# A change to a kernel

A Trainium2 kernel in raw Bass. Each change is traced through the code before it is run; then its result is given, and at the end why.

## The inputs

From the reference program:

~~~python
kernel_name = 'mk_conv_attn_hybrid_d2_conv_nchw256_r4_57004c'
~~~

The reference program's inputs, by name, type and shape:

~~~text
x: float32 [8, 64, 56, 56]
L0_conv_weight: float32 [64, 576]
L1_attn_Wq: float32 [64, 64]
L1_attn_bq: float32 [64]
L1_attn_Wk: float32 [64, 64]
L1_attn_bk: float32 [64]
L1_attn_Wv: float32 [64, 64]
L1_attn_bv: float32 [64]
L1_ffn_gate_w: float32 [64, 16]
L1_ffn_gate_b: float32 [16]
L1_ffn_w1: float32 [16, 64, 128]
L1_ffn_w2: float32 [16, 64, 128]
L1_ffn_w3: float32 [16, 128, 64]
~~~

## The kernel

This version passes the check below. Parts that the changes do not touch are left out, as marked.

~~~python
import concourse.bass as bass
from concourse import mybir
from contextlib import ExitStack
f32 = mybir.dt.float32
f32r = mybir.dt.float32r
i32 = mybir.dt.int32
u32 = mybir.dt.uint32
ALU = mybir.AluOpType
ACT = mybir.ActivationFunctionType
AX = mybir.AxisListType
BATCHES, CHANNELS, SIDE = 8, 64, 56
TOKENS = SIDE * SIDE
ROWS = 8
CHUNK = ROWS * SIDE
CHUNKS = TOKENS // CHUNK
ALL = BATCHES * CHUNKS
TILE = 112
PER = CHUNK // TILE
TILES = TOKENS // TILE
PAD = SIDE + 2
TAPS = 9
EXPERTS, HIDDEN, TOP = 16, 128, 2
SLOTS = 128
SORTED_MOST = TOP * TOKENS // SLOTS + EXPERTS - 1
SLICE = -(-SORTED_MOST // CHUNKS)
PAIRS = SLICE // 2
SORTED_TILES = SLICE * CHUNKS
DIGIT = EXPERTS.bit_length() - 1
LAST_PAIRS = -(-(SORTED_MOST - SLICE * (CHUNKS - 1)) // 2)
ALL_PAIRS = PAIRS * (CHUNKS - 1) + LAST_PAIRS
FX_PARTS = ((0, 3), (3, PAIRS))
OCOLS = CHANNELS + 1
GN_EPS, LN_EPS = 1e-5, 1e-5
ONE = 1
ZEROS = 16 * CHUNKS
assert SLICE % 2 == 0 and TOKENS % CHUNK == 0 and 0 < LAST_PAIRS <= FX_PARTS[0][1]
LAG = {"pre": -CHUNKS, "post": 1, "scatter": 1 + CHUNKS, "experts": 1 + 2 * CHUNKS, "combine": 1 + 3 * CHUNKS}
STEPS = [(2, "post", "attended"), (2, "pre", "normed"), (3, "post", "residual"), (3, "post", "norm2"),
         (3, "scatter", "rows"), (4, "held", "hold"), (4, "pre", "conv"), (4, "pre", "convolved"), (5, "post", "apply2"),
         (6, "post", "turned2"), (7, "pre", "tokens"), (8, "pre", "norm1"),
         (9, "post", "gate"), (10, "post", "picked"), (11, "post", "gate_exp"), (11, "pre", "apply1"),
         (12, "post", "gates"), (13, "pre", "turned"), (19, "combine", "combine"), (21, "combine", "combined"), (23, "stats", "stats"),
         (24, "stats", "mean"), (25, "stats", "deviation"), (26, "stats", "variance"), (27, "stats", "scale")]
EXPERT_STEPS = sorted(
    (at + 5 * g, order, name, g) for g in range(PAIRS) for at, order, name in
    ((1, 1, "fx"), (1, 2, "fx_low"), (3, 3, "hidden"), (3, 4, "gated"), (5, 0, "turn"), (7, 2, "down")))
EXPERT_STEPS_ALONE = sorted(
    (at + 4 * g, order, name, g) for g in range(PAIRS) for at, order, name in
    ((0, 0, "fx"), (0, 1, "fx_low"), (3, 0, "hidden"), (3, 1, "gated"), (5, 0, "turn"), (8, 1, "down")))
NEXT_QUERIES = 0
KEYS = slice(1, CHANNELS)
MAX_FROM, MAX_TO = 2, 25
GROUP = 4
Z_AFTER = 0
PROBS = 8
def wait_apart(engine, sem, value):
    engine.wait_ge(sem, value)
    engine.nop(nofuse=True)
class Link:
    def __init__(self, engine, sem, start):
        self.engine, self.sem, self.start, self.count = engine, sem, start, 0
    def __call__(self, instruction, apart=False):
        instruction.then_inc(self.sem, 1)
        self.count += 1
        (wait_apart if apart else type(self.engine).wait_ge)(self.engine, self.sem, ONE + self.start + self.count)
class At:
    def __init__(self, u, c):
        self.u, self.c, self.static = u, c, isinstance(c, int)
        self.n = CHUNKS * u + c
        self.attends = 0 <= u < BATCHES
        self.ahead = self.attends and not (u == BATCHES - 1 and self.static and c == CHUNKS - 1)
        self.next_u = u + 1 if self.static and c == CHUNKS - 1 else u
        self.next_c = 0 if self.static and c == CHUNKS - 1 else c + 1
    def index(self, stage):
        first = CHUNKS * self.u - LAG[stage] + (self.c if self.static else 1)
        last = first if self.static else first + CHUNKS - 3
        if last < 0:
            return 0
        if first >= ALL:
            return ALL
        return CHUNKS * self.u - LAG[stage] + self.c
    def active(self, stage):
        if stage == "held":
            return self.attends
        if stage == "stats":
            return 0 <= self.u + 2 < BATCHES
        first = CHUNKS * self.u - LAG[stage] + (self.c if self.static else 1)
        return 0 <= first < ALL
    def batch(self, stage):
        return (CHUNKS * self.u - LAG[stage] + (self.c if self.static else 1)) // CHUNKS
    def pair_count(self):
        return LAST_PAIRS if self.static and self.chunk("experts") == CHUNKS - 1 else PAIRS
    def pairs_before(self):
        index = self.index("experts")
        if isinstance(index, int):
            return index // CHUNKS * ALL_PAIRS + index % CHUNKS * PAIRS
        return self.batch("experts") * ALL_PAIRS + self.chunk("experts") * PAIRS
    def chunk(self, stage):
        return self.index(stage) - CHUNKS * self.batch(stage)
def iterations(engine, body):
    for u in range(-2, BATCHES + 4):
        if u == -2:
            body(At(u, CHUNKS - 1))
        elif u < BATCHES + 3:
            for c in range(CHUNKS):
                body(At(u, c))
        else:
            body(At(u, 0))
def build(nc, x, conv_w, wq, bq, wk, bk, wv, bv, gate_w, gate_b, w1, w2, w3, out):
    def scratch(name, shape):
        return nc.dram_tensor(name, shape, f32, kind="Internal").ap()
# ... lines 112 to 117 left out
    with ctx:
        def sb(name, shape, dt=f32):
            return ctx.enter_context(nc.sbuf_tensor(name, shape, dt))
        def pb(name, shape, dt=f32):
            return ctx.enter_context(nc.psum_tensor(name, shape, dt))
        ident = sb("ident", [128, 128])
        pair_mean = sb("pair_mean", [128, 128])
        before = sb("before", [TILE, TILE])
# ... lines 126 to 150 left out
            sb(f"gn_{n}", [128, 1]) for n in ("mean", "d", "q", "e", "var", "rstd", "bias")]
# ... lines 152 to 165 left out
        v_s = [sb(f"v_s{p}", [TILE, TILES, CHANNELS]) for p in range(2)]
        q_a = sb("q_a", [128, 2, CHUNK], f32r)
        q_b = sb("q_b", [128, 2, CHUNK], f32r)
        prob = [sb(f"prob{i}", [TILE, CHUNK]) for i in range(PROBS)]
# ... lines 170 to 183 left out
        gates = sb("gates", [TILE, 4, 2, TILES])
# ... lines 185 to 222 left out
        ps_o = pb("ps_o", [128, 512])
# ... lines 224 to 226 left out
        started = ctx.enter_context(nc.semaphore("started"))
# ... lines 228 to 239 left out
        s = {n: ctx.enter_context(nc.semaphore(n)) for n in names}
        block = ctx.enter_context(nc.Block())
        def cols(c):
            return bass.ds(c * CHUNK, CHUNK)
        def tiles(c):
            return bass.ds(c * PER, PER)
        def wide(ap, shape):
            return ap.to_broadcast(shape)
        def halo(at):
            if at.static and at.c == 0:
                return slice(1, ROWS + 2)
            return slice(0, ROWS + 1 if at.static and at.c == CHUNKS - 1 else ROWS + 2)
# ... lines 252 to 267 left out
            def load_halo(b, c, first, rows, count):
                wait_apart(sp, s["xconv_ready"], ONE + count)
                for half in range(2):
                    sp.dma_start(xh[64 * half:64 * half + 64, rows, :].rearrange("p h w -> p (h w)"),
                                 x_v[b, :, bass.ds(first * SIDE, (rows.stop - rows.start) * SIDE)])\
                        .then_inc(s["xh_in"], 16)
# ... lines 274 to 289 left out
            def store_out(at):
                k = at.index("combine")
                wait_apart(sp, s["out_ready"], ONE + k + 1)
                sp.dma_start(out_v[at.batch("combine"), :, cols(at.chunk("combine"))], out_s[:]).then_inc(s["stored"], 16)
# ... lines 294 to 351 left out
        def _(pool):
# ... lines 353 to 402 left out
            pool.wait_ge(s["gathered"], ZEROS + 0)
            def scatter(at):
                m, b = at.index("scatter"), at.batch("scatter")
                wait_apart(pool, s["slots_ready"], ONE + b + 1)
                wait_apart(pool, s["scattered"], ZEROS + m * (16 * TOP * PER))
                if b >= 2:
                    wait_apart(pool, s["fx_a_in"], ONE + (b - 1) * CHUNKS * 32)
                    wait_apart(pool, s["fx_b_in"], ONE + (b - 1) * (CHUNKS - 1) * 32)
                g.tensor_copy(slot_to[:], slot[:, b % 4, :, tiles(at.chunk("scatter"))]).then_inc(s["slot_to_ready"], 1)
                wait_apart(pool, s["slot_to_ready"], ONE + m + 1)
                wait_apart(pool, s["row_ready"], ONE + m + 1)
# ... lines 414 to 418 left out
            def gather(at):
                k, b = at.index("combine"), at.batch("combine")
                wait_apart(pool, s["fy_out"], ONE + (b + 1) * CHUNKS * 16)
                wait_apart(pool, s["c_ready"], ONE + k)
                g.tensor_copy(slot_of[:], slot[:, b % 4, :, tiles(at.chunk("combine"))]).then_inc(s["slot_of_ready"], 1)
                wait_apart(pool, s["slot_of_ready"], ONE + k + 1)
                for j in range(PER):
                    for m, got in enumerate((got1, got2)):
                        g.indirect_dma_start(
                            out=got[:, j, :], out_offset=None, in_=sorted_y[b % 2],
                            in_offset=bass.IndirectOffsetOnAxis(ap=slot_of[:, m, j:j + 1], axis=0)).then_inc(s["gathered"], 16)
            def norm1(at):
                wait_apart(pool, s["ln_var"], ONE + at.index("pre") + 1)
                g.tensor_tensor(ln_s[:, 3, :], ln_s[:, 2, :], minus_half[0:TILE, :], ALU.pow).then_inc(s["ln_rstd"], 1)
            def norm2(at):
                wait_apart(pool, s["r_var"], ONE + at.index("post") + 1)
                g.tensor_tensor(ln2_s[:, 3, :], ln2_s[:, 2, :], minus_half[0:TILE, :], ALU.pow).then_inc(s["r_rstd"], 1)
            def body(at):
                for stage, name in (("post", norm2), ("pre", norm1), ("combine", gather), ("scatter", scatter)):
                    if at.active(stage):
                        name(at)
                if at.active("stats") and at.static and at.c == CHUNKS - 1:
                    wait_apart(pool, s["gn_var_ready"], ONE + at.u + 3)
                    g.tensor_tensor(gn_rstd[:], gn_var[:], minus_half[:, 0:1], ALU.pow).then_inc(s["gn_rstd_ready"], 1)
            iterations(pool, body)
        @block.scalar
        def _(act):
            a = nc.scalar
            act.wait_ge(started, 1)
            def normed(at):
                n, rows = at.index("pre"), halo(at)
                act.wait_ge(s["gn_scale_ready"], ONE + at.batch("pre") + 1)
                act.wait_ge(s["xh_in"], ONE + (n + 1) * 32)
                act.wait_ge(s["xg_lo_ready"], ONE + n)
                a.activation(xg_f[:, rows, :], xh[:, rows, :], ACT.Identity, bias=gn_bias[:], scale=gn_rstd[:])\
                    .then_inc(s["xg_ready"], 1)
            def hold(at):
                wait_apart(act, s["o_used"], ONE + at.n)
                a.activation(tok_held[:], tok[:, tiles(at.c), :], ACT.Copy).then_inc(s["held"], 1)
            def tokens(at):
                n = at.index("pre")
                if at.attends:
                    act.wait_ge(s["held"], ONE + at.n + 1)
                wait_apart(act, s["tt_done"], ONE + n + 1)
                a.activation(tok[:, tiles(at.c), :],
                             ps_y[0:TILE, :].rearrange("p (t c) -> p t c", c=128)[:, :, 0:CHANNELS], ACT.Copy)\
                    .then_inc(s["tok_ready"], 1)
            def turned(at):
                n = at.index("pre")
                act.wait_ge(s["xt_done"], ONE + n + 1)
                a.activation(k_a[at.batch("pre") % 2][:, cols(at.c)], ps_y[:, 0:CHUNK], ACT.Copy).then_inc(s["k_ready"], 1)
            def turned2(at):
                r = at.index("post")
                act.wait_ge(s["r_t_done"], ONE + r + 1)
                act.wait_ge(s["logit_done"], ONE + r)
                a.activation(xn2T[:], ps_y[:, 0:CHUNK], ACT.Copy).then_inc(s["r_t_ready"], 1)
            def gate_exp(at):
                r = at.index("post")
                act.wait_ge(s["gate_d_ready"], ONE + r + 1)
                act.wait_ge(s["gate_ready"], ONE + r)
                a.activation(gate_e[:], gate_d[:], ACT.Exp).then_inc(s["gate_e_ready"], 1)
            def combined(at):
                k = at.index("combine")
                act.wait_ge(s["c_t_done"], ONE + k + 1)
                act.wait_ge(s["stored"], ONE + k * 16)
                a.activation(out_s[:], ps_y[0:CHANNELS, 0:CHUNK], ACT.Copy).then_inc(s["out_ready"], 1)
            def expert(at, name, pair):
                f = at.pairs_before() + pair
                if name == "fx":
                    act.wait_ge(s["fx_t_done"], ONE + f + 1)
                    act.wait_ge(s["h_done"], ONE + f)
                    a.activation(fx_hi[:], ps_z[:, 0:2 * SLOTS], ACT.Copy).then_inc(s["fx_hi_ready"], 1)
                elif name == "hidden":
                    act.wait_ge(s["h_done"], ONE + f + 1)
                    act.wait_ge(s["hid_ready"], ONE + f)
                    a.activation(th[:], ps_x[:].rearrange("p (t m h) -> p t m h", t=2, m=2)[:, :, 0, :],
                                 ACT.Tanh, scale=0.5).then_inc(s["th_ready"], 1)
                elif name == "turn":
                    act.wait_ge(s["ht_done"], ONE + f + 1)
                    act.wait_ge(s["y_done"], ONE + f)
                    a.activation(hidT[:], (ps_z if at.attends else ps_m[0])[:, 0:2 * SLOTS], ACT.Copy).then_inc(s["ht_ready"], 1)
                elif name == "down":
                    act.wait_ge(s["y_done"], ONE + f + 1)
                    if pair == 0:
                        act.wait_ge(s["fy_out"], ONE + at.index("experts") * 16)
                    a.activation(fy[:, 2 * pair:2 * pair + 2, :],
                                 (ps_x if at.attends else ps_m[1])[:, 0:2 * CHANNELS].rearrange("p (t c) -> p t c", c=CHANNELS),
                                 ACT.Copy, scale=0.5).then_inc(s["fy_ready"], 1)
            events = {"normed": normed, "hold": hold, "tokens": tokens, "turned": turned,
                      "turned2": turned2, "gate_exp": gate_exp, "combined": combined}
            def next_queries(n):
                act.wait_ge(s["q_done"], ONE + n + 1)
                a.activation(q_a[:, bass.ds(n % 2, 1), :].rearrange("p a c -> p (a c)"), ps_y[:, 0:CHUNK], ACT.Copy)\
                    .then_inc(s["qa_ready"], 1)
            def next_shift(n):
                wait_apart(act, s["shiftT_done"], ONE + n + 1)
                a.activation(q_a[0:1, bass.ds(n % 2, 1), :].rearrange("p a c -> p (a c)"), ps_y[0:1, 0:CHUNK], ACT.Copy)\
                    .then_inc(s["shift_ready"], 1)
            def body(at):
                for i in range(TILES):
                    if at.attends:
                        act.wait_ge(s["s_done"], ONE + at.n * TILES + (i + 1))
                        a.activation(prob[(at.n * TILES + i) % PROBS][:], ps_s[i % 2][0:TILE, 0:CHUNK], ACT.Exp).then_inc(s["p_ready"], 1)
                    if i == Z_AFTER and at.active("post"):
                        act.wait_ge(s["pv_done"], ONE + at.index("post") * TILES + TILES)
                        act.wait_ge(s["outp_done"], ONE + at.index("post"))
                        a.activation(z_s[:], ps_o[:, 0:CHUNK], ACT.Copy).then_inc(s["z_ready"], 1)
                    for step, stage, name in STEPS:
                        if step == i and name in events and at.active(stage):
                            events[name](at)
                    for step, _, name, pair in (EXPERT_STEPS if at.attends else EXPERT_STEPS_ALONE):
                        if step == i and at.active("experts") and pair < at.pair_count():
                            expert(at, name, pair)
                    if i == NEXT_QUERIES and at.ahead:
                        next_queries(at.n + 1)
                    if i == TILES - 1 and at.ahead:
                        next_shift(at.n + 1)
                if at.u == -1 and at.static and at.c == CHUNKS - 1:
                    next_queries(0)
                    next_shift(0)
            iterations(act, body)
        @block.vector
        def _(dve):
            v = nc.vector
            dve.wait_ge(started, 1)
            dve.wait_ge(s["weights_in"], ONE + 16 * 11)
            dve.wait_ge(s["consts"], ONE + 1)
            taps = raw_w[:, 0:TAPS * CHANNELS].rearrange("p (c k) -> p k c", k=TAPS)
            twice = xg_f[:].rearrange("p h w -> p (h w)")[:, 0:512]
            hi = k_a[0][:, 0:512]
            minus = lambda m, many: raw_a[:, m, 0:1].to_broadcast([CHANNELS, many])
            for twin in range(2):
                v.tensor_tensor(wq_a[:, twin, KEYS], raw_a[:, 0, KEYS], minus(0, CHANNELS - 1), ALU.subtract)
                v.tensor_tensor(wk_a[:, twin, KEYS], raw_a[:, 1, KEYS], minus(1, CHANNELS - 1), ALU.subtract)
# ... lines 553 to 588 left out
            def layer_norm(link, source, var_sem, ln_c, ln_s):
                link(v.tensor_reduce(ln_s[:, 0, :], source, AX.X, ALU.add))
                link(v.tensor_scalar(ln_s[:, 1, :], ln_s[:, 0, :], 1.0 / CHANNELS, None, ALU.mult))
                link(v.tensor_tensor(ln_c[:], source, ln_s[:, 1, :].unsqueeze(2).to_broadcast([TILE, PER, CHANNELS]),
                                     ALU.subtract))
                link(v.tensor_tensor(ln_q[:], ln_c[:], ln_c[:], ALU.mult))
                link(v.tensor_reduce(ln_s[:, 1, :], ln_q[:], AX.X, ALU.add))
                v.tensor_scalar(ln_s[:, 2, :], ln_s[:, 1, :], 1.0 / CHANNELS, LN_EPS, ALU.mult, ALU.add)\
                    .then_inc(s[var_sem], 1)
            def stats(at):
                n = at.n + 2 * CHUNKS
                if at.u == -2:
# ... lines 601 to 611 left out
            def last_of_image(event):
                return lambda at: event(at.u + 2) if at.static and at.c == CHUNKS - 1 else None
            def deviation(b):
                link = Link(dve, s["gn_link"], b * 4)
                dve.wait_ge(s["gn_mean_done"], ONE + b + 1)
                link(v.tensor_copy(gn_mean[:], ps_y[:, 0:1]))
                link(v.tensor_tensor(gn_d[:], gn_mv[:, 0:1], gn_mean[:], ALU.subtract))
                link(v.tensor_tensor(gn_q[:], gn_d[:], gn_d[:], ALU.mult))
                v.tensor_tensor(gn_e[:], gn_mv[:, 1:2], gn_q[:], ALU.add).then_inc(s["gn_dev_ready"], 1)
            def scale(b):
                link = Link(dve, s["gn_link"], b * 4 + 3)
                dve.wait_ge(s["gn_var_done"], ONE + b + 1)
                v.tensor_scalar(gn_var[:], ps_y[:, 1:2], GN_EPS, None, ALU.add).then_inc(s["gn_var_ready"], 1)
                dve.wait_ge(s["gn_rstd_ready"], ONE + b + 1)
                link(v.tensor_tensor(gn_q[:], gn_mean[:], gn_rstd[:], ALU.mult))
                v.tensor_scalar(gn_bias[:], gn_q[:], -1.0, None, ALU.mult).then_inc(s["gn_scale_ready"], 1)
            def normed(at):
                n, rows = at.index("pre"), halo(at)
                dve.wait_ge(s["xg_ready"], ONE + n + 1)
                dve.wait_ge(s["conv_done"], ONE + n)
                inner = (slice(None), rows, slice(1, 1 + SIDE))
                v.tensor_copy(xg_hi[inner], xg_f[:, rows, :]).then_inc(s["xg_hi_ready"], 1)
                if at.static and at.c in (0, CHUNKS - 1):
                    edge = 0 if at.c == 0 else ROWS + 1
# ... lines 636 to 639 left out
                v.tensor_tensor(xg_lo[inner], xg_f[:, rows, :], xg_hi[inner].bitcast(f32), ALU.subtract)\
                    .then_inc(s["xg_lo_ready"], 1)
            def conv(at):
                n = at.index("pre")
                dve.wait_ge(s["conv_done"], ONE + n + 1)
                dve.wait_ge(s["tt_done"], ONE + n)
                v.tensor_tensor(x_conv[:], ps_z[:, 0:CHUNK],
                                xh[:, 1:ROWS + 1, :].rearrange("p h w -> p (h w)"), ALU.add)\
                    .then_inc(s["xconv_ready"], 1)
            def norm1(at):
                n = at.index("pre")
                dve.wait_ge(s["tok_ready"], ONE + n + 1)
                layer_norm(Link(dve, s["ln_link"], n * 5), tok[:, tiles(at.c), :], "ln_var", ln_c, ln_s)
            def apply1(at):
                n, p = at.index("pre"), at.batch("pre") % 2
                link = Link(dve, s["xn_link"], n * 2)
                dve.wait_ge(s["ln_rstd"], ONE + n + 1)
                token = v_s[p][:, tiles(at.c), KEYS]
                link(v.tensor_tensor(token, ln_c[:, :, KEYS],
                                     ln_s[:, 3, :].unsqueeze(2).to_broadcast([TILE, PER, CHANNELS - 1]), ALU.mult))
                dve.wait_ge(s["xt_done"], ONE + n)
                link(v.tensor_copy(xn[:, :, 0, KEYS], token))
                v.tensor_tensor(xn[:, :, 1, KEYS], token, xn[:, :, 0, KEYS].bitcast(f32), ALU.subtract)\
                    .then_inc(s["xn_ready"], 1)
            def next_queries(n):
                dve.wait_ge(s["qa_ready"], ONE + n + 1)
                here = bass.ds(n % 2, 1)
                flat = lambda ap: ap.rearrange("p a c -> p (a c)")
                v.tensor_tensor(flat(q_b[:, here, :]), ps_y[:, 0:CHUNK], flat(q_a[:, here, :]).bitcast(f32), ALU.subtract)\
                    .then_inc(s["q_ready"], 1)
            def reduces(n, which):
                for m in which:
                    dve.wait_ge(s["max_done"], ONE + n * TILES + (m + 1))
                    v.tensor_reduce(max_part[:, m % PER, m // PER:m // PER + 1],
                                    ps_m[m % 2][0:TILE, 0:CHUNK], AX.X, ALU.max).then_inc(s["max_red"], 1)
            def max_total(n):
                dve.wait_ge(s["max_red"], ONE + (n + 1) * TILES)
                dve.wait_ge(s["shiftT_done"], ONE + n)
                v.tensor_reduce(max_neg[:], max_part[:], AX.X, ALU.max, negate=True).then_inc(s["maxneg_ready"], 1)
# ... lines 679 to 692 left out
            def rows(at):
                m = at.index("scatter")
                dve.wait_ge(s["scattered"], ZEROS + m * (16 * TOP * PER))
                v.tensor_copy(row_now[:], xn2[:, tiles(at.chunk("scatter")), :]).then_inc(s["row_ready"], 1)
            def norm2(at):
                r = at.index("post")
                dve.wait_ge(s["o_used"], ONE + r + 1)
                layer_norm(Link(dve, s["ln2_link"], r * 5), t_now[:], "r_var", ln2_c, ln2_s)
            def apply2(at):
                r = at.index("post")
                if at.active("scatter"):
                    dve.wait_ge(s["row_ready"], ONE + at.index("scatter") + 1)
                dve.wait_ge(s["r_rstd"], ONE + r + 1)
                for to in (xn2[:, tiles(at.chunk("post")), :], xn2_now[:, :, 0:CHANNELS]):
                    last = v.tensor_tensor(to, ln2_c[:], ln2_s[:, 3, :].unsqueeze(2).to_broadcast([TILE, PER, CHANNELS]),
                                           ALU.mult)
                last.then_inc(s["r_xn_ready"], 1)
            def gate(at):
                r, b, here = at.index("post"), at.batch("post"), tiles(at.chunk("post"))
                dve.wait_ge(s["logit_done"], ONE + r + 1)
# ... lines 713 to 730 left out
            def gates_of(at):
                r, b, here = at.index("post"), at.batch("post"), tiles(at.chunk("post"))
                link = Link(dve, s["gates_link"], r * 2)
                dve.wait_ge(s["gate_e_ready"], ONE + r + 1)
                link(v.tensor_scalar(gate_d[:], gate_e[:], 1.0, None, ALU.add))
                link(v.reciprocal(gates[:, b % 4, 0, here], gate_d[:]))
                v.tensor_tensor(gates[:, b % 4, 1, here], gate_e[:], gates[:, b % 4, 0, here], ALU.mult)\
                    .then_inc(s["gate_ready"], 1)
            flat3 = lambda t: t[:].rearrange("p e t -> p (e t)")
            def route_pick(b):
                dve.wait_ge(s["gate_ready"], ONE + (b + 1) * CHUNKS)
                v.tensor_tensor(picks[:], pick1[:], pick2[:], ALU.add).then_inc(s["picks_ready"], 1)
            def route_total(b, link):
                dve.wait_ge(s["total_done"], ONE + b + 1)
                v.tensor_copy(flat3(in_tile), ps_y[0:TILE, 0:EXPERTS * TILES]).then_inc(s["total_ready"], 1)
                dve.wait_ge(s["total_ready"], ONE + b + 1)
            def route_rank(b, link):
                link(v.tensor_tensor_scan(flat3(upto), not_first[:], flat3(in_tile), 0.0, ALU.mult, ALU.add))
                link(v.tensor_scalar(total_i[:], upto[:, :, TILES - 1], float(SLOTS - 1), None, ALU.add))
                link(v.tensor_tensor(upto[:], upto[:], in_tile[:], ALU.subtract))
                dve.wait_ge(s["rank_done"], ONE + b + 1)
                v.tensor_tensor(flat3(upto), flat3(upto), ps_y[0:TILE, 0:EXPERTS * TILES], ALU.add).then_inc(s["rank_ready"], 1)
                dve.wait_ge(s["rank_ready"], ONE + b + 1)
            def route_runs(b, link):
                shift = SLOTS.bit_length() - 1
                link(v.tensor_scalar(total_i[:], total_i[:], shift, shift, ALU.arith_shift_right, ALU.arith_shift_left))
                link(v.tensor_copy(padded[:], total_i[:]))
                link(v.tensor_tensor_scan(run_end[:], ones[:, 0:EXPERTS], padded[:], 0.0, ALU.mult, ALU.add))
                link(v.tensor_tensor(run_start[:], run_end[:], padded[:], ALU.subtract))
            def route_start(b, link):
                link(v.tensor_tensor(upto[:], upto[:], run_start[:].unsqueeze(2).to_broadcast([TILE, EXPERTS, TILES]), ALU.add))
            def route_slot(b, link, m):
                link(v.tensor_tensor(picks[:], (pick1, pick2)[m][:], upto[:], ALU.mult))
                link(v.tensor_reduce(slot_f[:, m, :], picks[:].rearrange("p e t -> p t e"), AX.X, ALU.add))
            def route_slots(b, link):
                v.tensor_copy(slot[:, b % 4, :, :], slot_f[:]).then_inc(s["slots_ready"], 1)
                dve.wait_ge(s["slots_ready"], ONE + b + 1)
# ... lines 768 to 782 left out
            ROUTE = {15: route_total, 16: route_rank, 17: route_runs, 18: route_start, 19: lambda b, l: route_slot(b, l, 0),
# ... lines 784 to 786 left out
            def expert(at, name, pair):
                f = at.pairs_before() + pair
                if name == "fx_low":
                    dve.wait_ge(s["fx_hi_ready"], ONE + f + 1)
                    v.tensor_tensor(fx_lo[:], ps_z[:, 0:2 * SLOTS], fx_hi[:].bitcast(f32), ALU.subtract)\
                        .then_inc(s["fx_lo_ready"], 1)
                elif name == "gated":
                    dve.wait_ge(s["th_ready"], ONE + f + 1)
                    both = ps_x[:].rearrange("p (t m h) -> p t m h", t=2, m=2)
                    v.scalar_tensor_tensor(out=up[:], in0=th[:], scalar=1.0, in1=both[:, :, 0, :],
                                           op0=ALU.add, op1=ALU.mult).then_inc(s["f_link"], 1)
                    dve.wait_ge(s["f_link"], ONE + f + 1)
                    dve.wait_ge(s["ht_done"], ONE + f)
                    v.tensor_tensor(hid[:], up[:], both[:, :, 1, :], ALU.mult).then_inc(s["hid_ready"], 1)
            def combine(at):
                k, b = at.index("combine"), at.batch("combine")
                dve.wait_ge(s["gathered"], ZEROS + (k + 1) * (16 * TOP * PER))
                dve.wait_ge(s["tc_in"], ONE + (k + 1) * 16)
                link = Link(dve, s["c_link"], k * 2)
                for m, got in enumerate((got1, got2)):
                    last = v.tensor_tensor(got[:], got[:], gates[:, b % 4, m, tiles(at.chunk("combine"))].unsqueeze(2)
                                           .to_broadcast([TILE, PER, CHANNELS]), ALU.mult)
                link(last)
                link(v.tensor_tensor(got1[:], got1[:], got2[:], ALU.add))
                dve.wait_ge(s["c_t_done"], ONE + k)
                v.tensor_tensor(t_out[:, :, 0:CHANNELS], tc[:], got1[:], ALU.add).then_inc(s["c_ready"], 1)
# ... lines 813 to 816 left out
            def body(at):
# ... lines 818 to 821 left out
                for i in range(TILES):
                    if at.ahead:
                        reach = max_reach(i)
                        reduces(at.n + 1, range(done, reach))
                        done = reach
                    for step, stage, name in STEPS:
                        if step == i and name in events and at.active(stage):
                            events[name](at)
                    for step, _, name, pair in (EXPERT_STEPS if at.attends else EXPERT_STEPS_ALONE):
                        if step == i and at.active("experts") and pair < at.pair_count():
                            expert(at, name, pair)
                    if i == 3 and at.u == -1:
                        expert_weights(at.c)
                    if routes and i == 14:
                        route_pick(b)
                    if routes and i in ROUTE:
                        ROUTE[i](b, link)
                    if i == NEXT_QUERIES and at.ahead:
                        next_queries(at.n + 1)
                    if i == TILES - 1 and at.ahead:
                        max_total(at.n + 1)
                assert not routes or link.count == 25, link.count
                if at.u == -1 and at.static and at.c == CHUNKS - 1:
                    next_queries(0)
                    reduces(0, range(TILES))
                    max_total(0)
                    expert_weights(CHUNKS)
            iterations(dve, body)
        @block.tensor
        def _(pe):
            t = nc.tensor
            pe.wait_ge(started, 1)
            pe.wait_ge(s["consts"], ONE + 1)
            twice = xg_f[:].rearrange("p h w -> p (h w)")
            pe.wait_ge(s["aug_ready"], ONE + 1)
            t.matmul(ps_y[:, 0:128], wq_a[:].rearrange("p a c -> p (a c)"), wk_a[:].rearrange("p a c -> p (a c)"),
                     start=True, stop=True)
            t.transpose(ps_y[:, 128:128 + CHANNELS], wv_a[:].rearrange("p a c -> p (a c)"), ident[0:CHANNELS, 0:CHANNELS])\
# ... lines 860 to 869 left out
            def maxima(n, u, which):
                for m in which:
                    if m == 0:
                        pe.wait_ge(s["qa_ready"], ONE + n + 1)
                    if m >= 2:
                        pe.wait_ge(s["max_red"], ONE + n * TILES + (m - 1))
                    kb, j = m // PER, m % PER
                    if m == 0:
                        pe.wait_ge(s["k_ready"], ONE + (u + 1) * CHUNKS - 1)
                    if m == TILES - PER:
                        pe.wait_ge(s["k_ready"], ONE + (u + 1) * CHUNKS)
                    t.matmul(ps_m[m % 2][0:TILE, 0:CHUNK],
                             q_a[:, bass.ds(n % 2, 1), j * TILE:(j + 1) * TILE].rearrange("p a c -> p (a c)"),
                             k_a[u % 2][:, kb * CHUNK:(kb + 1) * CHUNK], start=True, stop=True).then_inc(s["max_done"], 1)
            def shift(n):
                pe.wait_ge(s["maxneg_ready"], ONE + n + 1)
                for j in range(PER):
                    last = t.transpose(ps_y[:, j * TILE:(j + 1) * TILE],
                                       max_neg[:, j:j + 1].to_broadcast([TILE, 128]), ident[0:TILE, 0:TILE])
                last.then_inc(s["shiftT_done"], 1)
            def scores(at, i):
                p = at.u % 2
                if i == 0:
                    pe.wait_ge(s["shift_ready"], ONE + at.n + 1)
                    pe.wait_ge(s["q_ready"], ONE + at.n + 1)
                if i >= 2:
                    pe.wait_ge(s["p_ready"], ONE + at.n * TILES + (i - 1))
                keys, now = slice(i * TILE, (i + 1) * TILE), bass.ds(at.n % 2, 1)
                t.matmul(ps_s[i % 2][0:TILE, 0:CHUNK], k_a[p][:, keys], q_a[:, now, :].rearrange("p a c -> p (a c)"),
                         start=True, stop=False)
                t.matmul(ps_s[i % 2][0:TILE, 0:CHUNK], k_a[p][:, keys], q_b[:, now, :].rearrange("p a c -> p (a c)"),
                         start=False, stop=True).then_inc(s["s_done"], 1)
            def weigh(n, u, first):
                if first == 0:
                    pe.wait_ge(s["z_ready"], ONE + n)
                for i in range(first, first + GROUP):
                    pe.wait_ge(s["p_ready"], ONE + n * TILES + (i + 1))
                    side = 64 * (i % 2)
                    t.matmul(ps_o[side:side + CHANNELS, 0:CHUNK], v_s[u % 2][:, i, :], prob[(n * TILES + i) % PROBS][:],
                             start=(i < 2), stop=(i >= TILES - 2)).then_inc(s["pv_done"], 1)
            class Bank:
                def __init__(self):
                    self.readers = []
                def take(self, *readers):
                    for name, count in self.readers:
                        wait_apart(pe, s[name], ONE + count)
                    self.readers = list(readers)
            bank_x, bank_y, bank_z, bank_turn, bank_down = Bank(), Bank(), Bank(), Bank(), Bank()
            def conv(at):
                n = at.index("pre")
                bank_z.take(("xconv_ready", n + 1))
                pe.wait_ge(s["xg_lo_ready"], ONE + n + 1)
                for k in range(TAPS):
                    for part in (xg_hi, xg_lo):
                        last = t.matmul(ps_z[:, 0:CHUNK], wT[:, k, :], part[:, k // 3:k // 3 + ROWS, k % 3:k % 3 + SIDE],
                                        start=(k == 0 and part is xg_hi), stop=(k == TAPS - 1 and part is xg_lo))
                last.then_inc(s["conv_done"], 1)
            def tokens(at):
                n = at.index("pre")
                bank_y.take(("tok_ready", n + 1))
                wait_apart(pe, s["xconv_ready"], ONE + n + 1)
                for j in range(PER):
                    last = t.transpose(ps_y[0:TILE, j * 128:(j + 1) * 128], x_conv[:, j * TILE:(j + 1) * TILE], ident[:])
                last.then_inc(s["tt_done"], 1)
            def turned(at):
                n = at.index("pre")
                bank_y.take(("k_ready", n + 1))
                pe.wait_ge(s["xn_ready"], ONE + n + 1)
                for j in range(PER):
                    last = t.transpose(ps_y[:, j * TILE:(j + 1) * TILE],
                                       xn[:, j, :, :].bitcast(f32).rearrange("p a b -> p (a b)"),
                                       ident[0:TILE, 0:TILE])
                last.then_inc(s["xt_done"], 1)
            def queries(n, u, c):
                bank_y.take(("q_ready", n + 1))
                pe.wait_ge(s["k_ready"], ONE + n + 1)
                t.matmul(ps_y[:, 0:CHUNK], qk_hi[:], k_a[u % 2][:, cols(c)], start=True, stop=False)
                t.matmul(ps_y[:, 0:CHUNK], qk_lo[:], k_a[u % 2][:, cols(c)], start=False, stop=True).then_inc(s["q_done"], 1)
            def attended(at):
                r = at.index("post")
                bank_y.take(("o_used", r + 1))
                pe.wait_ge(s["z_ready"], ONE + r + 1)
                for j in range(PER):
                    last = t.matmul(ps_y[0:TILE, j * OCOLS:(j + 1) * OCOLS], z_s[:, j * TILE:(j + 1) * TILE], w_out[:],
                                    start=True, stop=True)
                last.then_inc(s["outp_done"], 1)
            def turned2(at):
                r = at.index("post")
                bank_y.take(("r_t_ready", r + 1))
                wait_apart(pe, s["r_xn_ready"], ONE + r + 1)
                for j in range(PER):
                    last = t.transpose(ps_y[:, j * TILE:(j + 1) * TILE], xn2_now[:, j, :], ident[0:TILE, 0:TILE])
                last.then_inc(s["r_t_done"], 1)
            def gate(at):
                r = at.index("post")
                bank_y.take(("logit_used", r + 1))
                for j in range(PER):
                    last = t.matmul(ps_y[0:TILE, j * EXPERTS:(j + 1) * EXPERTS], xn2T[:, j * TILE:(j + 1) * TILE],
                                    gate_s[:], start=True, stop=True)
                last.then_inc(s["logit_done"], 1)
            def combined(at):
                k = at.index("combine")
                bank_y.take(("out_ready", k + 1))
                wait_apart(pe, s["c_ready"], ONE + k + 1)
                for j in range(PER):
                    last = t.transpose(ps_y[:, j * TILE:(j + 1) * TILE], t_out[:, j, :], ident[0:TILE, 0:TILE])
                last.then_inc(s["c_t_done"], 1)
            def mean(at):
                if at.static and at.c == CHUNKS - 1:
                    b = at.u + 2
                    bank_y.take(("gn_var_ready", b + 1))
                    pe.wait_ge(s["gn_mean_ready"], ONE + b + 1)
                    t.matmul(ps_y[:, 0:1], pair_mean[:], gn_mv[:, 0:1], start=True, stop=True).then_inc(s["gn_mean_done"], 1)
            def variance(at):
                if at.static and at.c == CHUNKS - 1:
                    b = at.u + 2
                    pe.wait_ge(s["gn_dev_ready"], ONE + b + 1)
                    t.matmul(ps_y[:, 1:2], pair_mean[:], gn_e[:], start=True, stop=True).then_inc(s["gn_var_done"], 1)
            flat_picks = picks[:].rearrange("p e t -> p (e t)")
            def route_total(b):
                bank_y.take(("total_ready", b + 1))
                pe.wait_ge(s["picks_ready"], ONE + b + 1)
                t.matmul(ps_y[0:TILE, 0:EXPERTS * TILES], ones[:], flat_picks, start=True, stop=True).then_inc(s["total_done"], 1)
            def route_rank(b):
                bank_y.take(("rank_ready", b + 1))
                t.matmul(ps_y[0:TILE, 0:EXPERTS * TILES], before[:], flat_picks, start=True, stop=True).then_inc(s["rank_done"], 1)
            picked = {}
            def expert(at, name, pair):
                f = at.pairs_before() + pair
                if name == "fx":
                    if pair == FX_PARTS[0][0]:
                        pe.wait_ge(s["fx_a_in"], ONE + (at.index("experts") + 1) * 32)
                    if pair == FX_PARTS[1][0]:
                        pe.wait_ge(s["fx_b_in"], ONE + (at.batch("experts") * (CHUNKS - 1) + at.chunk("experts") + 1) * 32)
                    if pair == 0:
                        pe.wait_ge(s["w3_in"], ONE + 16)
                        pe.wait_ge(s["experts_ready"], ONE + at.batch("experts") + 1)
                    bank_z.take(("fx_lo_ready", f + 1))
                    for j in range(2):
                        last = t.transpose(ps_z[:, j * SLOTS:(j + 1) * SLOTS],
                                           fx[:, 2 * pair + j, :, :].rearrange("p a b -> p (a b)"), ident[:])
                    last.then_inc(s["fx_t_done"], 1)
                    for part, (first, last) in enumerate(FX_PARTS):
                        if pair == first:
                            code = pe.value_load(
                                codes[0:1, at.batch("experts") % 4, bass.ds(at.chunk("experts"), 1), part:part + 1]
                                .rearrange("p a b -> p (a b)"), min_val=0, max_val=EXPERTS ** (2 * (last - first)) - 1)
                            for j in range(2 * (last - first)):
                                picked[2 * first + j] = (code >> (j * DIGIT)) & (EXPERTS - 1)
                elif name == "hidden":
                    bank_x.take(("hid_ready", f + 1))
                    pe.wait_ge(s["fx_lo_ready"], ONE + f + 1)
                    for j in range(2):
                        for part in (fx_hi, fx_lo):
                            last = t.matmul(ps_x[:, j * 2 * HIDDEN:(j + 1) * 2 * HIDDEN], part[:, j * SLOTS:(j + 1) * SLOTS],
                                            w12[:, bass.ds(picked[2 * pair + j], 1), :].rearrange("p a b -> p (a b)"),
                                            start=(part is fx_hi), stop=(part is fx_lo))
                    last.then_inc(s["h_done"], 1)
                elif name == "turn":
                    (bank_z if at.attends else bank_turn).take(("ht_ready", f + 1))
                    pe.wait_ge(s["hid_ready"], ONE + f + 1)
                    for j in range(2):
                        last = t.transpose((ps_z if at.attends else ps_m[0])[:, j * SLOTS:(j + 1) * SLOTS], hid[:, j, :],
                                           ident[:])
                    last.then_inc(s["ht_done"], 1)
                elif name == "down":
                    (bank_x if at.attends else bank_down).take(("fy_ready", f + 1))
                    pe.wait_ge(s["ht_ready"], ONE + f + 1)
                    for j in range(2):
                        last = t.matmul((ps_x if at.attends else ps_m[1])[:, j * CHANNELS:(j + 1) * CHANNELS], hidT[:, j * SLOTS:(j + 1) * SLOTS],
                                        w3s[:, bass.ds(picked[2 * pair + j], 1), :].rearrange("p a b -> p (a b)"),
                                        start=True, stop=True)
                    last.then_inc(s["y_done"], 1)
# ... lines 1043 to 1045 left out
            def body(at):
                pre, post, k = (at.index(n) for n in ("pre", "post", "combine"))
                bank_x.readers = [("fy_ready", at.pairs_before())]
                bank_z.readers = [("ht_ready", at.pairs_before()), ("xconv_ready", pre)]
                bank_turn.readers = [("ht_ready", at.pairs_before()), ("max_red", ALL * TILES)]
                bank_down.readers = [("fy_ready", at.pairs_before()), ("max_red", ALL * TILES)]
                bank_y.readers = [] if at.attends and not (at.static and at.c == 0) else \
                    [("k_ready", pre), ("logit_used", post), ("out_ready", k),
                     ("rank_ready", min(max(at.u - (at.static and at.c == 0), 0), BATCHES)),
                     ("gn_var_ready", min(max(at.u + 2, 0), BATCHES))]
                routes = at.static and at.c == 0 and at.active("post")
                done = 0
                for i in range(TILES):
                    if at.attends:
                        scores(at, i)
                    reach = max_reach(i)
                    if at.ahead:
                        maxima(at.n + 1, at.next_u, range(done, min(done + 1, reach)))
                    first = i - 1 - GROUP
                    if i % GROUP == 1 and first >= 0 and at.attends:
                        weigh(at.n, at.u, first)
                    if at.ahead:
                        maxima(at.n + 1, at.next_u, range(min(done + 1, reach), reach))
                        done = reach
                    if i == NEXT_QUERIES and at.ahead:
                        queries(at.n + 1, at.next_u, at.next_c)
                    for step, stage, name in STEPS:
                        if step == i and name in events and at.active(stage):
                            events[name](at)
                    for step, _, name, pair in (EXPERT_STEPS if at.attends else EXPERT_STEPS_ALONE):
                        if step == i and at.active("experts") and pair < at.pair_count():
                            expert(at, name, pair)
                    if routes and i == 15:
                        route_total(at.batch("post"))
                    if routes and i == 16:
                        route_rank(at.batch("post"))
                if at.ahead:
                    bank_y.take()
                    shift(at.n + 1)
                if at.attends:
                    weigh(at.n, at.u, TILES - GROUP)
                if at.u == -1 and at.static and at.c == CHUNKS - 1:
                    queries(0, 0, 0)
                    maxima(0, 0, range(TILES))
                    bank_y.take()
                    shift(0)
            iterations(pe, body)
def max_reach(i):
    return min(TILES, max(0, -(-(i - MAX_FROM + 1) * TILES // (MAX_TO - MAX_FROM))))
INPUTS = ["x", "L0_conv_weight", "L1_attn_Wq", "L1_attn_bq", "L1_attn_Wk", "L1_attn_bk", "L1_attn_Wv", "L1_attn_bv",
          "L1_ffn_gate_w", "L1_ffn_gate_b", "L1_ffn_w1", "L1_ffn_w2", "L1_ffn_w3"]
def kernel(**inputs):
    import numpy as np
    import concourse.bacc as bacc
    from concourse.bass_utils import run_bass_kernel_spmd
    nc = bacc.Bacc("TRN2", target_bir_lowering=False, num_devices=1)
    arrays, args = {}, []
    for name in INPUTS:
        a = np.ascontiguousarray(inputs[name])
        arrays[f"in_{name}"] = a
        args.append(nc.dram_tensor(f"in_{name}", a.shape, mybir.dt.from_np(a.dtype), kind="ExternalInput").ap())
    args.append(nc.dram_tensor("out_x", (BATCHES, CHANNELS, SIDE, SIDE), f32, kind="ExternalOutput").ap())
# ... lines 1108 to 1110 left out
~~~

## The check

Each version is built for the chip and then run in the instruction-level simulator with its race detector on. The run must end, and the outputs must be finite and agree with the reference within bounds. A version can fail by a data race, a semaphore race, a deadlock, NaN or inf, wrong values, a read of memory that it has not written, or a refusal by the build. The simulator fills memory that was never written with NaN and refuses most reads of bytes that still belong to an earlier tile. The race detector takes semaphore waits and drains, with what follows from them, as order. Queue order serves between TensorE's matmuls and transposes, except in the row-tile case below; on another engine it does not order a compute instruction's write after an earlier compute instruction's read, whatever the distance. It also counts as data races, when nothing orders them, two engines on one PSUM bank and 32-partition quadrant, reads included; two matmuls from different row tiles of one tiling mode into one bank and quadrant; and two Pool instructions in which different Q7 cores both read or both write the same 16 partitions, the cores being counted from each operand's start partition. A wait on an engine's compute instruction covers its earlier compute instructions. Most reads of SBUF or PSUM bytes last written under another tensor's name are refused, padding included.

## Change 1, to the kernel above

~~~diff
--- before.py
+++ after.py
@@ -35,12 +35,12 @@
 ZEROS = 16 * CHUNKS
 assert SLICE % 2 == 0 and TOKENS % CHUNK == 0 and 0 < LAST_PAIRS <= FX_PARTS[0][1]
 LAG = {"pre": -CHUNKS, "post": 1, "scatter": 1 + CHUNKS, "experts": 1 + 2 * CHUNKS, "combine": 1 + 3 * CHUNKS}
-STEPS = [(2, "post", "attended"), (2, "pre", "normed"), (3, "post", "residual"), (3, "post", "norm2"),
-         (3, "scatter", "rows"), (4, "held", "hold"), (4, "pre", "conv"), (4, "pre", "convolved"), (5, "post", "apply2"),
-         (6, "post", "turned2"), (7, "pre", "tokens"), (8, "pre", "norm1"),
-         (9, "post", "gate"), (10, "post", "picked"), (11, "post", "gate_exp"), (11, "pre", "apply1"),
-         (12, "post", "gates"), (13, "pre", "turned"), (19, "combine", "combine"), (21, "combine", "combined"), (23, "stats", "stats"),
-         (24, "stats", "mean"), (25, "stats", "deviation"), (26, "stats", "variance"), (27, "stats", "scale")]
+STEPS = [(2, "pre", "normed"), (3, "scatter", "rows"),
+         (4, "post", "attended"), (4, "post", "residual"), (4, "post", "norm2"), (4, "pre", "conv"), (4, "pre", "convolved"),
+         (6, "held", "hold"), (6, "post", "apply2"), (7, "pre", "tokens"), (8, "post", "turned2"), (8, "pre", "norm1"),
+         (10, "post", "gate"), (11, "post", "picked"), (12, "post", "gate_exp"), (12, "pre", "apply1"),
+         (13, "post", "gates"), (14, "pre", "turned"), (19, "combine", "combine"), (21, "combine", "combined"), (21, "stats", "stats"),
+         (22, "stats", "mean"), (23, "stats", "deviation"), (24, "stats", "variance"), (25, "stats", "scale")]
 EXPERT_STEPS = sorted(
     (at + 5 * g, order, name, g) for g in range(PAIRS) for at, order, name in
     ((1, 1, "fx"), (1, 2, "fx_low"), (3, 3, "hidden"), (3, 4, "gated"), (5, 0, "turn"), (7, 2, "down")))
@@ -50,9 +50,10 @@
 NEXT_QUERIES = 0
 KEYS = slice(1, CHANNELS)
 MAX_FROM, MAX_TO = 2, 25
-GROUP = 4
-Z_AFTER = 0
+GROUP = 2
+Z_AFTER = 1
 PROBS = 8
+SHIFT = 26
 def wait_apart(engine, sem, value):
     engine.wait_ge(sem, value)
     engine.nop(nofuse=True)
@@ -531,7 +532,7 @@
                             expert(at, name, pair)
                     if i == NEXT_QUERIES and at.ahead:
                         next_queries(at.n + 1)
-                    if i == TILES - 1 and at.ahead:
+                    if i == SHIFT and at.ahead:
                         next_shift(at.n + 1)
                 if at.u == -1 and at.static and at.c == CHUNKS - 1:
                     next_queries(0)
@@ -838,7 +839,7 @@
                         ROUTE[i](b, link)
                     if i == NEXT_QUERIES and at.ahead:
                         next_queries(at.n + 1)
-                    if i == TILES - 1 and at.ahead:
+                    if i == MAX_TO and at.ahead:
                         max_total(at.n + 1)
                 assert not routes or link.count == 25, link.count
                 if at.u == -1 and at.static and at.c == CHUNKS - 1:
@@ -902,11 +903,16 @@
             def weigh(n, u, first):
                 if first == 0:
                     pe.wait_ge(s["z_ready"], ONE + n)
-                for i in range(first, first + GROUP):
-                    pe.wait_ge(s["p_ready"], ONE + n * TILES + (i + 1))
-                    side = 64 * (i % 2)
-                    t.matmul(ps_o[side:side + CHANNELS, 0:CHUNK], v_s[u % 2][:, i, :], prob[(n * TILES + i) % PROBS][:],
-                             start=(i < 2), stop=(i >= TILES - 2)).then_inc(s["pv_done"], 1)
+                for half in range(2):
+                    for i in range(first, first + GROUP):
+                        if half == 0:
+                            pe.wait_ge(s["p_ready"], ONE + n * TILES + (i + 1))
+                        side, these = 64 * (i % 2), slice(half * (CHUNK // 2), (half + 1) * (CHUNK // 2))
+                        last = t.matmul(ps_o[side:side + CHANNELS, these], v_s[u % 2][:, i, :],
+                                        prob[(n * TILES + i) % PROBS][:, these], start=(i < 2 and half == 0),
+                                        stop=(i >= TILES - 2 and half == 1), skip_group_check=True)
+                        if half == 1:
+                            last.then_inc(s["pv_done"], 1)
             class Bank:
                 def __init__(self):
                     self.readers = []
@@ -1064,6 +1070,8 @@
                     first = i - 1 - GROUP
                     if i % GROUP == 1 and first >= 0 and at.attends:
                         weigh(at.n, at.u, first)
+                    if i == 1 and at.active("post"):
+                        weigh(at.index("post"), at.batch("post"), TILES - GROUP)
                     if at.ahead:
                         maxima(at.n + 1, at.next_u, range(min(done + 1, reach), reach))
                         done = reach
@@ -1075,15 +1083,13 @@
                     for step, _, name, pair in (EXPERT_STEPS if at.attends else EXPERT_STEPS_ALONE):
                         if step == i and at.active("experts") and pair < at.pair_count():
                             expert(at, name, pair)
+                    if i == SHIFT and at.ahead:
+                        bank_y.take()
+                        shift(at.n + 1)
                     if routes and i == 15:
                         route_total(at.batch("post"))
                     if routes and i == 16:
                         route_rank(at.batch("post"))
-                if at.ahead:
-                    bank_y.take()
-                    shift(at.n + 1)
-                if at.attends:
-                    weigh(at.n, at.u, TILES - GROUP)
                 if at.u == -1 and at.static and at.c == CHUNKS - 1:
                     queries(0, 0, 0)
                     maxima(0, 0, range(TILES))
~~~

### Trace

1. Hunks, in order.
 - STEPS: attended, residual and norm2 go to 4, hold and apply2 to 6, turned2 to 8, gate to 10, picked to 11, gate_exp and apply1 to 12, gates to 13, turned to 14; the stats family moves two earlier, ending at 25. Touches ps_y, tok, tok_held, xn2.
 - GROUP 4 to 2, Z_AFTER 0 to 1, new SHIFT = 26.
 - ACT: `next_shift` from i == 27 to i == 26 (q_a row 0, ps_y, shift_ready).
 - DVE: `max_total` from i == 27 to i == MAX_TO = 25 (max_neg, maxneg_ready).
 - `weigh`: two column halves of 224, start only in half 0, pv_done only in half 1 (ps_o, prob, v_s).
 - PE body: the last group of a chunk is weighed at i == 1 of the next; shift moves to i == 26; both tail blocks are removed.

2. Do the halves in `weigh` keep the accumulation? At first = 0, half 0 issues i=0 with start on partitions 0-63 and i=1 with start on 64-127, columns 0-223. The Trainium skill's PSUM page says such a matmul clears the bits of the whole bank over the quadrants it writes, so half 1 on columns 224-447 finds clear bits and overwrites, and later groups add. No start follows between, so no partial sum is lost. Row tiles: both operands start at partition 0, so only column tiles differ. Closed.

3. Does the group count cover 28 tiles? `i % GROUP == 1 and first >= 0` with first = i-3 gives i = 3, 5, ..., 27 and first = 0, 2, ..., 24. The remaining first = 26 runs at i == 1 of the next iteration through `at.index("post")` = n-1. pv_done rises by 2 per group, 28 per chunk, which meets `ONE + at.index("post") * TILES + TILES`. For n = 0, post is inactive; for u = 8, c = 0, post is 55 and the branch is outside `at.attends`, so the last chunk is finished. Closed.

4. Can the z copy collide or stall? ACT at i=1 waits pv_done 28n; PE issues that tail group at i=1 right after scores(1), needing only p_ready values of the earlier chunk. PE's first group of chunk n, at i=3, waits `z_ready` ONE+n, so ps_o is not overwritten while ACT reads it. `outp_done` guards z_s. No cycle.

5. Slots of prob and v_s: prob slot of tile j is rewritten by tile j+8. Tiles 26, 27 of chunk n-1 are weighed at i=1, while ACT rewrites those slots at i=6, 7, after s_done of scores issued after the weigh. Closed. At a batch change v_s[u % 2] tiles 26-27 are read at (u+1, 0), i=1, and DVE then writes tiles 0-3 at step 12. Closed.

6. hold at 6: it waits `o_used` ONE+n, which residual at DVE step 4 raises for r = n-1; ACT's tokens at 7 waits `held`. tok is saved before it is overwritten. The residual's own lines are left out, and nothing is claimed about them beyond this.

7. ps_y order on PE: queries 0, attended 4, tokens 7, turned2 8, gate 10, turned 14, route 15 and 16, combined 21, mean 22, variance 24, shift 26. Each user but variance calls `bank_y.take`; variance waits `gn_dev_ready`, after the mean's read. Shift at 26 takes gn_var_ready, out_ready or k_ready as the case may be. No step after 25 uses ps_y. After shift, queries of the next chunk follow scores(0), which waits `shift_ready`, so ACT's copy has ended. route_pick at 14 still follows gates at 13. Closed.

8. Maxima: max_reach(24) = ceil(23*28/23) = 28, so all reduces precede `max_total` at 25, and PE's shift at 26 gets maxneg_ready. All maxima reading q_a's next slot are queued before shift, so row 0 is not overwritten early. Closed.

9. The removed tail `weigh(at.n, at.u, TILES - GROUP)` carried waits: p_ready up to n*28 + 28, that is, ACT's exp of tiles 26 and 27 complete before PE left chunk n. Who relied on that? `scores` waits p_ready only `if i >= 2`. For i = 0 and 1 it writes ps_s[0] and ps_s[1] with no wait of its own on their last readers, exp of tiles 26 and 27 of the previous chunk (28 is even, so tile 27 is in ps_s[1]).

10. ps_s[0]: scores(0) of chunk 1 waits `shift_ready` ONE+2. ACT raises it by next_shift at i == 26, after exp of tile 26 in the same iteration. A wait on an engine's compute instruction covers its earlier compute instructions, so tile 26 is covered. Closed.

11. ps_s[1]: ACT's exp of tile 27 comes at i = 27, after next_shift at 26, so shift_ready no longer covers it. Formerly next_shift was at i == 27, after that exp, so it gave the order a second time; both covers are gone.

12. Is there another wait between? PE in chunk 0, i = 27: scores(27) waits p_ready 26; weigh(24) waits p_ready up to 26. Then chunk 1, i = 0: scores(0) waits shift_ready and q_ready (q_ready 2, raised by DVE at i=0 of chunk 0). maxima at i = 0 and 1 is empty, since max_reach gives 0. queries at i=0: bank_y.readers is [] for c != 0, and `k_ready` ONE+3 was met a batch ago. Experts have no step 0 when attending; they are inactive here anyway. Then i = 1: scores(1) writes ps_s[1] at once; the p_ready 27 and 28 waits come later, inside the new i == 1 weigh. At c == 0 the listed readers (k_ready, logit_used, out_ready, rank_ready, gn_var_ready) all come from before ACT's i = 27 exp. So nothing orders exp of tile 27 of chunk 0, reading ps_s[1][0:112, 0:448], against scores(1) of chunk 1 writing the same bank and quadrants.

13. Could s_done order it the other way? ACT waits s_done 28 before that exp, which orders it after scores(27) only, and s_done 30 is a later increment. The two stay unordered. The Trainium skill's PSUM page states that a TensorE write beside a ScalarE read of one bank and quadrant is a collision; the hardware does not stall it.

14. Remaining hunks: the operands (halves of prob, 224-column outputs inside one bank) are legal; no new tensor is read before a write. No deadlock appeared in steps 4, 7 and 8.

15. Weighing: one fault, present in every attended chunk change from chunk 0 to 1 on, independent of schedule as far as order goes: PE's scores(1) against ACT's exp of the previous tile 27. The expected failure is an unordered access to ps_s[1].

Verdict before the run: it fails with a data race (chance of passing: 6 in 100).

### Result

The version failed with a data race.

~~~text
PsumBankConflict: PSUM bank conflict (core 0): PE WRITE(ps_s1) and the earlier Activation READ(ps_s1) both use PSUM bank 1, partitions 0-31, and nothing orders them: the earlier instruction is Activation instruction #57 and engine PE is only synchronized with Activation instructions through #56.
Prior Instruction I-6288 : ACT Activation wait:S[s_done]>=29 out=[dt.float32@prob3_set:[[448, 112], [1, 448]]] in=[dt.float32@ps_s1_set:[[512, 112], [1, 448]], 0, 1, 0] func=ActivationFunctionType.Exp  update:S[p_ready]++1
Current Instruction I-25690 :  PE Matmult out=[dt.float32@ps_s1_set:[[512, 112], [1, 448]]] in=[dt.float32r@q_a_set+448:[[896, 128], [1, 448]], dt.float32r@k_a0_set+112:[[3136, 128], [1, 112]]] start_tensor_calc=True stop_tensor_calc=False tile_size=(128, 128) tile_position=(0, 0) 
~~~

## Trying a fix

Steps 11 and 12 found this. `s_done` 29 and `prob3` mark Activation #57 as exp of chunk 0's tile 27; `q_a_set+447+1` and `k_a0_set+112` mark `scores(1)` of chunk 1. PE, synchronized through #56, needs `p_ready` ONE + n * TILES before that write.

~~~diff
--- before.py
+++ after.py
@@ -894,5 +894,5 @@
                     pe.wait_ge(s["shift_ready"], ONE + at.n + 1)
                     pe.wait_ge(s["q_ready"], ONE + at.n + 1)
-                if i >= 2:
+                if i >= 1:
                     pe.wait_ge(s["p_ready"], ONE + at.n * TILES + (i - 1))
                 keys, now = slice(i * TILE, (i + 1) * TILE), bass.ds(at.n % 2, 1)
~~~

At i = 1 the wait becomes ONE + n * TILES, which counts the exp of the previous tile 27, so the bank is free before the write. For chunk 0 it asks only the base value. ACT reaches that exp without needing the new `scores(1)`, so no cycle arises. Bank `ps_s[0]` stays covered by `shift_ready`. What remains is a second fault hidden in left-out lines touched by the moved steps. Chance of passing: 85 in 100.

The patched version passed the check.

The pass confirms that the wait on `p_ready` at i = 1 was what the version lacked; the patched version was not run on a chip. The patch cures the fault and gives up only the unordered start of `scores(1)`; the moved steps all stay, though no run tested any of them alone. The cause writes `q_a_set+447+1`; the message prints `q_a_set+448`.

## Why change 1 failed

The rule is that two engines on one PSUM bank and quadrant must be ordered; it stands in the check's description and in the Trainium skill's PSUM page.

Before the change, `next_shift` after the last exp and the tail `weigh` protected tile 1's write. A chip is exposed too: that page says a TensorE write at the same time as a ScalarE read of one bank and quadrant is not arbitrated, raises `PSUM_COLLISION` and mostly gives the reader wrong data.

The trace in hindsight. Steps 9 to 12 decided it.

Step 7 is false where it says "Shift at 26 takes gn_var_ready, out_ready or k_ready": at u = 1, 2 and 3 with c = 0, `route_rank` at 16 is the last taker and `combined` is not yet active, so shift takes `rank_ready`. `bank_y.take()` waits for that too, so its closure stands.

Step 6 leaned on the left-out residual lines. The patched version passes with the rest of change 1 in place, so the doubts about the column halves, the moved steps and the late tail `weigh` are settled together for the simulator.

To carry over. When a signal such as `next_shift` is moved earlier, or a tail block with its waits is moved past the next chunk's first writes, recheck the first trips that skip their own wait (`if i >= 2`): for each buffer, find which remaining wait covers the last reader of the previous chunk.
